# A change to a kernel

A Trainium2 kernel in raw Bass. Each change is traced through the code before it is run; then its result is given, and at the end why.

## The inputs

From the reference program:

~~~python
kernel_name = 'mk_xattn_seq_d2_seqx_r4_06a0a1'
~~~

The reference program's inputs, by name, type and shape:

~~~text
x: float32 [8, 100, 512]
ctx_2048: float32 [8, 361, 512]
mask_BxS2_bf1: bool [8, 361]
L0_xattn_ln1_scale: float32 [512]
L0_xattn_ln1_offset: float32 [512]
L0_xattn_wq1: float32 [512, 2048]
L0_xattn_bq1: float32 [2048]
L0_xattn_wk1: float32 [512, 2048]
L0_xattn_bk1: float32 [2048]
L0_xattn_wv1: float32 [512, 2048]
L0_xattn_bv1: float32 [2048]
L0_xattn_wo1: float32 [2048, 512]
L0_xattn_bo1: float32 [512]
L0_xattn_bias_k1: float32 [1, 1, 16, 128]
L0_xattn_bias_v1: float32 [1, 1, 16, 128]
L0_xattn_ln2_scale: float32 [512]
L0_xattn_ln2_offset: float32 [512]
L0_xattn_wq2: float32 [512, 2048]
L0_xattn_bq2: float32 [2048]
L0_xattn_wk2: float32 [512, 2048]
L0_xattn_bk2: float32 [2048]
L0_xattn_wv2: float32 [512, 2048]
L0_xattn_bv2: float32 [2048]
L0_xattn_wo2: float32 [2048, 512]
L0_xattn_bo2: float32 [512]
L0_xattn_bias_k2: float32 [1, 1, 16, 128]
L0_xattn_bias_v2: float32 [1, 1, 16, 128]
L0_xattn_ln_mlp_scale: float32 [512]
L0_xattn_ln_mlp_offset: float32 [512]
L0_xattn_w_fc1: float32 [512, 2048]
L0_xattn_b_fc1: float32 [2048]
L0_xattn_w_fc2: float32 [2048, 512]
L0_xattn_b_fc2: float32 [512]
L1_xattn_ln1_w: float32 [512]
L1_xattn_ln1_b: float32 [512]
L1_xattn_q_w: float32 [512, 512]
L1_xattn_q_b: float32 [512]
L1_xattn_k_w: float32 [512, 512]
L1_xattn_k_b: float32 [512]
L1_xattn_v_w: float32 [512, 512]
L1_xattn_v_b: float32 [512]
L1_xattn_cproj_w: float32 [512, 512]
L1_xattn_cproj_b: float32 [512]
L1_xattn_ln2_w: float32 [512]
L1_xattn_ln2_b: float32 [512]
L1_xattn_fc_w: float32 [512, 2048]
L1_xattn_fc_b: float32 [2048]
L1_xattn_proj_w: float32 [2048, 512]
L1_xattn_proj_b: float32 [512]
~~~

## The kernel

This version passes the check below. Parts that the changes do not touch are left out, as marked.

~~~python
import itertools
from contextlib import ExitStack
import concourse.bass as bass
from concourse import mybir
ALU = mybir.AluOpType
ACT = mybir.ActivationFunctionType
F32 = mybir.dt.float32
F32R = mybir.dt.float32r
U8 = mybir.dt.uint8
P = 128
BATCH, LQ, LK, D = 8, 100, 361, 512
NB = BATCH // 2
ROWS = NB * LQ
LT = LK + 1
DC = D // P
TC = 3
TK = [P, P, LT - 2 * P]
PW = TC * P
HEADS = 16
# ... lines 20 to 29 left out
NG = 12
MAXH = 6
BROWS = MAXH * LQ
LAG = 2
LAG1 = 3
PB = 3
# ... lines 36 to 52 left out
def column_table():
    at, n = {}, 0
    for name, rows in COLUMNS:
        at[name] = n
        n += rows
    return at
def stage_of(G):
    return (G // 3) % 2, (G // 3) // 2
def heads(G):
    return GROUP_HEADS[G % 3] if 0 <= G < NG else 0
def first_head(G):
    return FIRST_HEAD[G % 3]
def tile_rows(G):
    return TILE_ROWS[heads(G)]
def tiles_of(G):
    return heads(G) * LQ // tile_rows(G)
def passes(G):
    return 1 if heads(G) == 5 else 2
def pass_columns(G, k):
    width = heads(G) * LQ // passes(G)
    return k * width, (k + 1) * width
TILES = [(G, b, j) for G in range(NG) for b in range(NB) for j in range(tiles_of(G))]
TILE = {tile: n for n, tile in enumerate(TILES)}
UNITS = [(G, b, c, k) for G in range(NG) for b in range(NB) for c in range(DC) for k in range(passes(G))]
UNIT = {unit: n for n, unit in enumerate(UNITS)}
NT, NU = len(TILES), len(UNITS)
NH = sum(heads(G) for G in range(NG))
def last_tile(G, b=NB - 1):
    return TILE[G, b, tiles_of(G) - 1] + 1
def last_unit(G, b=NB - 1, c=DC - 1):
    return UNIT[G, b, c, passes(G) - 1] + 1
# ... lines 84 to 102 stand in the diff
PROJ = [projections(G) for G in range(NG + 1)]
PROJ_OUT = []
for items_ in PROJ:
    for kind_, G_, h_ in items_:
        if kind_ in "qv":
            PROJ_OUT.append((kind_, G_, h_, 0))
        elif kind_ == "k":
            PROJ_OUT += [(kind_, G_, h_, c_) for c_ in range(DC)]
PROJ_AT = {key: n for n, key in enumerate(PROJ_OUT)}
PROJ_HIGH = list(itertools.accumulate(key[0] != "v" for key in PROJ_OUT))
HEAD_AT = {("v", G, h): sum(heads(g) for g in range(G)) + h for G in range(NG) for h in range(heads(G))}
# ... lines 114 to 126 left out
RAW_GROUPS = [0, 3]
# ... lines 128 to 136 left out
def job_list():
    jobs = [(-1, n, item) for n, item in enumerate(item for items in PROJ for item in items if item[0] != "e")]
    def add(due, *key):
# ... lines 140 to 162 left out
FIRST_JOB = [sum(len([1 for item in items if item[0] != "e"]) for items in PROJ[:G]) for G in range(NG + 2)]
# ... lines 164 to 173 left out
MASK_DUE = [296, 297] + [T_ATT1 + 4 * (b - 1) + 1 for b in range(2, BATCH)]
def build(nc, T, out):
# ... lines 176 to 178 left out
             ("L1_xattn_ln2_w", "L1_xattn_ln2_b")]
    mlp = [("L0_xattn_b_fc1", "L0_xattn_b_fc2", ACT.Gelu),
# ... lines 181 to 186 stand in the diff
        def sb(name, shape, dt, at=None, skip=0):
            size = 4 if dt != U8 else 1
            for s in shape[1:]:
                size *= s
            if at is None:
                where = place["next"]
                place["next"] += (size + 31) // 32 * 32
            else:
                where = at + skip
            place[name] = where
            assert where + size <= 229344, (name, where + size)
            return nc.alloc_sbuf_tensor_at(name, shape, dt, offset=where)
        QU = sb("QU", [P, 2, DC, NB * BROWS], F32R)
        pT = sb("pT", [P, 2, 2, TC * BROWS], F32R)
        p0_all = sb("p0_all", [P, NB, BROWS], F32)
        ctxN = sb("ctxN", [P, DC, 2, PW], F32R)
        hT0 = sb("hT", [P, 2, DC * ROWS], F32R)
        xT = sb("xT", [P, 2, DC * ROWS], F32)
        mring = sb("mring", [P, MS, 2, D], F32R)
# ... lines 206 to 217 stand in the diff
        mean_w = sb("mean_w", [P, P], F32)
        extra_v = sb("extra_v", [P, 2, HEADS], F32)
        stat = sb("stat", [P, 16], F32)
        nmax, denom, rden, eps = stat[:, 0:4], stat[:, 4:8], stat[:, 8:12], stat[:, 12:13]
        ctxT_raw = sb("ctxT_raw", [P, 2, 2, TRA], F32, place["ctxT"])
        ctxN_raw = sb("ctxN_raw", [P, DC, 2, PW], F32, place["ctxN"])
        qT = sb("qT", [P, 2, NB * BROWS], F32R, place["pT"])
        v_parts = sb("v_parts", [P, 2, 2, ROWS], F32R, place["pT"], 19200)
# ... lines 226 to 235 left out
        w1 = sb("w1", [P, 4, 2, D], F32R, place["ctxN"] - 4096)
        w1_raw = sb("w1_raw", [P, 4, 2, D], F32, place["ctxN"] - 4096)
        mask_u8 = sb("mask_u8", [P, 2, 364], U8, place["p0_all"], 3200)
        q3 = sb("q3", [3 * HD1, 2, HG, 4 * LQ], F32R, place["QU"])
        k3 = sb("k3", [3 * HD1, 2, HG, LT], F32R, place["QU"], 12800)
        v1 = sb("v1", [P, 2, 2, TC * D], F32R, place["QU"], 25600)
        kw = sb("kw", [P, 4, 2, D], F32R, place["QU"], 50176)
        kw_raw = sb("kw_raw", [P, 4, 2, D], F32, place["QU"], 50176)
# ... lines 244 to 250 stand in the diff
        M_BANK, N_BANK, E_BANK = 5, 0, 3
        T_BANK = [4, 5]
        U_BANK = [6, 7]
        O_BANK = [4, 5, 6, 7]
        ACC = [2, 3, 4, 7]
# ... lines 256 to 260 left out
        def sem(name):
            return ctx.enter_context(nc.semaphore(name))
        S.cols_in = sem("cols_in")
        S.ident_cleared = sem("ident_cleared")
# ... lines 265 to 270 stand in the diff
        S.w_hi = sem("w_hi")
        S.wb_hi = sem("wb_hi")
        S.w_ready = sem("w_ready")
        S.proj_mm = sem("proj_mm")
# ... lines 275 to 287 stand in the diff
        S.o_mm = sem("o_mm")
        S.nm_ready = sem("nm_ready")
        S.exp_ready = sem("exp_ready")
        S.rden_ready = sem("rden_ready")
        S.p_ready = sem("p_ready")
        S.pt_hi = sem("pt_hi")
        S.pt_lo = sem("pt_lo")
        S.p0_copied = sem("p0_copied")
        S.u_hi = sem("u_hi")
        S.u_lo = sem("u_lo")
        S.v_hi = sem("v_hi")
        S.v_lo = sem("v_lo")
        S.x_add = sem("x_add")
        S.ln_sum = sem("ln_sum")
        S.ln_mean = sem("ln_mean")
        S.ln_cent = sem("ln_cent")
        S.ln_sq = sem("ln_sq")
        S.ln_ss = sem("ln_ss")
        S.ln_var = sem("ln_var")
        S.ln_std = sem("ln_std")
        S.ln_rstd = sem("ln_rstd")
        S.ln_cs = sem("ln_cs")
        S.ln_y = sem("ln_y")
        S.ln_hi = sem("ln_hi")
        S.ln_lo = sem("ln_lo")
        S.up_mm = sem("up_mm")
        S.dn_mm = sem("dn_mm")
        S.m_mm = sem("m_mm")
        S.m_gelu = sem("m_gelu")
        S.m_hi = sem("m_hi")
        S.m_lo = sem("m_lo")
        S.m_add = sem("m_add")
        S.q1_mm = sem("q1_mm")
        S.q1_hi = sem("q1_hi")
        S.q1_lo = sem("q1_lo")
        S.mask_a = sem("mask_a")
        S.mask_ready = sem("mask_ready")
        S.k1_mm = sem("k1_mm")
        S.k1_hi = sem("k1_hi")
        S.k1_lo = sem("k1_lo")
        S.v1_mm = sem("v1_mm")
        S.v1_hi = sem("v1_hi")
        S.v1_lo = sem("v1_lo")
        S.s1_mm = sem("s1_mm")
        S.nm1_ready = sem("nm1_ready")
        S.exp1_ready = sem("exp1_ready")
        S.rden1_ready = sem("rden1_ready")
        S.p1_ready = sem("p1_ready")
        S.p1_act = sem("p1_act")
        S.t1_mm = sem("t1_mm")
        S.pt1_hi = sem("pt1_hi")
        S.pt1_lo = sem("pt1_lo")
        S.a_mm = sem("a_mm")
        S.y_hi = sem("y_hi")
        S.y_lo = sem("y_lo")
        S.at_in = sem("at_in")
        S.k1_out = [sem(f"k1_out{k}") for k in range(2)]
        S.k3_in = [sem(f"k3_in{k}") for k in range(2)]
        S.k1w_in = sem("k1w_in")
        S.k1w_hi = sem("k1w_hi")
        S.k1w_lo = sem("k1w_lo")
        S.v1w_in = sem("v1w_in")
        S.v1w_hi = sem("v1w_hi")
        S.v1w_lo = sem("v1w_lo")
        S.c_mm = sem("c_mm")
        S.c_add = sem("c_add")
        S.cT_hi = sem("cT_hi")
        S.cT_lo = sem("cT_lo")
        S.cN_hi = sem("cN_hi")
        S.cN_lo = sem("cN_lo")
        S.cN_last = sem("cN_last")
        S.x0_in = [sem(f"x0_in{k}") for k in range(2)]
        S.table_a = sem("table_a")
        S.x_in = [sem(f"x_in{k}") for k in range(2)]
        S.w_in = [sem(f"w_in{k}") for k in range(STAGE)]
# ... lines 363 to 368 stand in the diff
        S.qm_in = [sem(f"qm_in{k}") for k in range(2)]
        S.out_saved = [sem(f"out_saved{k}") for k in range(2)]
        def f32(ap):
            return ap.bitcast(F32)
        def two(t):
            return [t[:, p_] for p_ in range(2)]
# ... lines 375 to 402 left out
        def hT_c(hT, p_, c):
            return hT[:, p_, c * ROWS:(c + 1) * ROWS]
# ... lines 405 to 408 left out
        def qu_head(p_, c, h):
            return by_batch(QU[:, p_, c])[:, :, h * LQ:(h + 1) * LQ]
        def q_head(p_, h):
# ... lines 412 to 417 stand in the diff
            return pT[:, b % 2, p_].rearrange("p (t n) -> p t n", t=TC)[:, :, j * tile_rows(G):(j + 1) * tile_rows(G)]
        def turned_from(n):
            return bank[T_BANK[n % 2]][:, 0:TC * tile_rows(TILES[n][0])].rearrange("p (t n) -> p t n", t=TC)
        def sum_bank(G, b, c, k):
            first, last = pass_columns(G, k)
            return bank[U_BANK[UNIT[G, b, c, k] % 2]][:, 0:last - first]
        def sum_part(G, b, c, k, p_):
            first, last = pass_columns(G, k)
# ... lines 426 to 428 left out
        def p_rows(t, h):
# ... lines 430 to 432 left out
        def head_col(name, G, h):
            layer = stage_of(G)[1]
# ... lines 435 to 475 left out
        CPROJ_BANK = [1, 6]
# ... lines 477 to 499 left out
        def _(sp):
# ... lines 501 to 507 left out
            def save_ctxT(i):
                sp.wait_ge(S.cT_lo, 2 * SAVED.index(i) + 2)
                for p_ in range(2):
                    sp.dma_start(c_dram[batch_of(i), :, p_], f32(ctxT[:, i % 2, p_, :])).then_inc(S.ctx_saved[i % 2], 16)
            def load_ctxT(i):
                if i >= 2:
                    before = i - 2
                    if before < NB * NG:
                        sp.wait_ge(S.s_mm, last_tile(before // NB, before % NB))
                        if before in SAVED:
                            sp.wait_ge(S.ctx_saved[before % 2], 32 * (SAVED.index(before) // 2 + 1))
                    else:
                        sp.wait_ge(S.k1_mm, 4 * (before - NB * NG) + 4)
                        sp.wait_ge(S.v1_mm, TC * (before - NB * NG) + TC)
# ... lines 522 to 525 left out
                batch = batch_of(i) if i < NB * NG else i - NB * NG
                sp.wait_ge(S.ctx_saved[batch % 2], 32 * (batch // 2 + 1))
                for p_ in range(2):
                    sp.dma_start(f32(ctxT[:, i % 2, p_, :]), c_dram[batch, :, p_]).then_inc(S.ctxT_in[i % 2], 16)
            def load_ctxN(G, b, c):
                if b:
                    sp.wait_ge(S.u_mm, last_unit(G, b - 1, c))
                elif G:
# ... lines 534 to 546 stand in the diff
                for p_ in range(2):
                    k = qs_of(Q)[0]
                    sp.dma_start(q_dram[half * NB:(half + 1) * NB, :, p_, j, :].rearrange("b p n -> p b n"),
                                 f32(qs[k][:, p_, :]).rearrange("p (b n) -> p b n", b=NB)).then_inc(S.qs_out[k], 16)
            def load_q(b):
# ... lines 552 to 555 left out
                else:
                    sp.wait_ge(S.s1_mm, HEADS * (b - 1))
# ... lines 558 to 582 left out
            def load_values_weight():
                sp.wait_ge(S.proj_done, len(PROJ_OUT))
# ... lines 585 to 592 left out
            def load_mask(b):
                if b < 2:
                    sp.wait_ge(S.proj_done, len(PROJ_OUT))
# ... lines 596 to 611 left out
            load_jobs(STAGE + MS)
            for c in range(DC):
                load_ctxN(0, 0, c)
# ... lines 615 to 620 stand in the diff
                    break
                n = tiles_of(G)
                for i in range(group_steps(G)):
                    if G in RAW_GROUPS and i in (0, 1):
                        save_ctxT(NB * G + i)
                    if G in RAW_GROUPS and i in (2 * n, 3 * n):
# ... lines 627 to 634 stand in the diff
                        elif k == passes(G) - 1 and G < NG - 1:
                            load_ctxN(G + 1, 0, c)
            for F in range(NF):
# ... lines 638 to 683 left out
        def _(pool):
            nc.gpsimd.memset(ident[:], 0.0).then_inc(S.ident_cleared, 1)
# ... lines 686 to 701 stand in the diff
                    pool.wait_ge(S.u_mm, NU)
                elif kind == "1c" and key[1] == 1:
                    pool.wait_ge(S.v1_mm, BATCH * TC)
                elif M_AT[key] >= MS:
                    pool.wait_ge(*released(IN_M[M_AT[key] - MS]))
            def split(j):
# ... lines 708 to 713 left out
                else:
                    place_free(key)
                    nc.gpsimd.tensor_scalar(hi, src, 1.0, 1.0, ALU.mult, ALU.mult).then_inc(S.w_hi, 1)
                    pool.wait_ge(S.w_hi, POOL_HIGH[j])
                nc.gpsimd.tensor_tensor(lo, src, f32(hi), ALU.subtract).then_inc(S.w_ready, 1)
            def convert_mask(b):
                if b < 2:
                    pool.wait_ge(S.proj_done, len(PROJ_OUT))
                else:
                    pool.wait_ge(S.nm1_ready, HEADS * (b - 1))
# ... lines 724 to 728 left out
                nc.gpsimd.tensor_scalar(mask, mask, -1.0, FMAX, ALU.add, ALU.mult).then_inc(S.mask_ready, 1)
# ... lines 730 to 778 left out
            extra = [(due, 3, convert_mask, b) for b, due in enumerate(MASK_DUE)]
# ... lines 780 to 791 left out
        def _(pe):
            def split_mms(dst, parts_l, parts_r, first, last):
                order = [(0, 0), (0, 1), (1, 0)]
                for k, (a, b) in enumerate(order):
                    mm = pe.matmul(dst, parts_l[a], parts_r[b], start=first and k == 0,
# ... lines 797 to 803 left out
            def first_mean():
                for c in range(DC):
                    pe.wait_ge(S.x0_in[c // 2], 16)
                    mm = pe.matmul(bank[M_BANK][:, 0:ROWS], mean_w[:], x_c(0, c), start=c == 0, stop=c == DC - 1)
                mm.then_inc(S.ln_mean, 1)
            def first_var():
                for c in range(DC):
                    pe.wait_ge(S.ln_sq, c + 1)
                    mm = pe.matmul(bank[T_BANK[0]][:, 0:ROWS], mean_w[:], ln_q[0][:, c, :], start=c == 0, stop=c == DC - 1)
# ... lines 813 to 822 left out
            def proj_bank_free(key):
                n = PROJ_AT[key]
                if n >= 3:
                    pe.wait_ge(S.proj_done, n - 2)
            def queries(G, h):
                key = ("q", G, h)
                tile_ready(key)
                if h == 0 and G:
                    pe.wait_ge(S.nm_ready, last_tile(G - 1))
# ... lines 832 to 835 left out
                for c in range(DC):
# ... lines 837 to 839 left out
                    mm = split_mms(proj_bank(("q", G, h, 0)), w_cols(key, c), [hT_c(hT0, 0, c), hT_c(hT0, 1, c)],
                                   c == 0, c == DC - 1)
                mm.then_inc(S.proj_mm, 1)
            def fold(G, h):
                key = ("k", G, h)
                tile_ready(key)
                pe.wait_ge(S.proj_done, PROJ_AT["q", G, h, 0] + 1)
                for c in range(DC):
# ... lines 848 to 867 stand in the diff
                if j == 0:
                    if loaded_raw(i):
# ... lines 870 to 872 left out
                if b == 0:
                    pe.wait_ge(S.proj_done, PROJ_AT["k", G, j + 1, DC - 1] + 1)
                    if j == 0:
                        pe.wait_ge(S.proj_done, proj_after(G))
                pe.wait_ge(S.e_put, n + 1)
                first, last = tile_columns(G, b, j)
                for c in range(DC):
                    mm = split_mms(bank[2 + n % 2][0:tile_rows(G), 2:LT + 2], [QU[:, p_, c, first:last] for p_ in range(2)],
                                   ctxT_c(i, c), c == 0, c == DC - 1)
                mm.then_inc(S.s_mm, 1)
            def turn(n):
                G, b, j = TILES[n]
                size = tile_rows(G)
# ... lines 886 to 890 left out
                for t in range(TC):
                    mm = pe.transpose(bank[T_BANK[n % 2]][:, t * size:(t + 1) * size],
                                      prob[0:size, n % PB, t * P:(t + 1) * P], ident[0:size, 0:size])
                mm.then_inc(S.t_mm, 1)
            def value_sums(G, b, c, k):
                un = UNIT[G, b, c, k]
                first, last = pass_columns(G, k)
                if c == 0 and k == 0:
                    pe.wait_ge(S.pt_lo, last_tile(G, b))
# ... lines 900 to 908 left out
                for t in range(TC):
                    K = TK[t]
                    mm = split_mms(sum_bank(G, b, c, k), [ctxN[0:K, c, p_, t * P:(t + 1) * P] for p_ in range(2)],
# ... lines 912 to 914 left out
            def values(G, h):
# ... lines 916 to 920 left out
                for c in range(DC):
                    mm = split_mms(proj_bank(("v", G, h, 0)), w_cols(key, c), [qu_head(p_, c, h) for p_ in range(2)],
                                   c == 0, c == DC - 1)
                mm.then_inc(S.proj_mm, 1)
            def project(G, h):
                key = ("o", G, h)
                tile_ready(key)
                last = h == heads(G) - 1
# ... lines 929 to 931 left out
                for c in range(DC):
                    mm = split_mms(bank[O_BANK[c]][:, 0:ROWS], w_cols(key, c), two(v_parts[:, v_slot(G, h)]),
# ... lines 934 to 937 left out
            def up(f):
# ... lines 939 to 956 left out
                for c in range(DC):
                    mm = split_mms(up_bank(f), w_cols(key, c), [hT_c(hT, 0, c), hT_c(hT, 1, c)],
                                   c == 0, c == DC - 1)
                mm.then_inc(S.up_mm, 1)
            def down(f):
# ... lines 962 to 973 left out
                for c in range(DC):
                    mm = split_mms(bank[ACC[c]][:, 0:ROWS], w_cols(key, c), gelu_parts(f),
# ... lines 976 to 979 left out
            def queries1(Q):
# ... lines 981 to 989 left out
                for c in range(DC):
                    mm = split_mms(q1_bank(Q), w_cols(key, c), [hT_c(hT0, 0, c), hT_c(hT0, 1, c)], c == 0, c == DC - 1)
                mm.then_inc(S.q1_mm, 1)
            def values1(b, t, chunks):
# ... lines 994 to 1004 left out
                for c in chunks:
                    mm = split_mms(v1_bank(b, t)[0:TK[t], :], ctxT_c(i, c, t * P, t * P + TK[t]),
# ... lines 1007 to 1009 left out
            def keys1(s, chunks):
# ... lines 1011 to 1022 left out
                for c in chunks:
                    w = [kw[:, j, p_, c * P:(c + 1) * P] for p_ in range(2)]
                    mm = split_mms(bank[K1_BANK][:, 0:LT], w, ctxT_c(i, c), c == 0, c == DC - 1)
# ... lines 1026 to 1040 left out
            def turn1(u):
# ... lines 1042 to 1047 left out
                for t in range(TC):
                    mm = pe.transpose(bank[T1_BANK[u % 2]][:, t * LQ:(t + 1) * LQ], prob1[0:LQ, u % PB, t * P:(t + 1) * P],
                                      ident[0:LQ, 0:LQ])
                mm.then_inc(S.t1_mm, 1)
            def value_sums1(s, t):
                b, j = divmod(s, 4)
                K = TK[t]
# ... lines 1055 to 1061 left out
                mm = split_mms(bank[A1_BANK][:, 0:ROWS],
# ... lines 1063 to 1065 left out
                if t == TC - 1:
                    mm.then_inc(S.a_mm, 1)
            def project1(half, c):
# ... lines 1069 to 1078 left out
                for j in range(4):
                    mm = split_mms(bank[CPROJ_BANK[half]][:, 0:ROWS], w_cols(("1c", half, j), c),
                                   [attnT[half][:, p_, j * ROWS:(j + 1) * ROWS] for p_ in range(2)], j == 0, j == 3)
                mm.then_inc(S.c_mm, 1)
# ... lines 1083 to 1086 left out
            for G in range(NG + 1):
                for kind, g, h in PROJ[G]:
                    if G == NG and (kind, h) == ("o", MAXH - 1):
                        up(0)
                    if kind == "q":
                        queries(g, h)
# ... lines 1093 to 1099 stand in the diff
                        project(g, h)
                if G == NG:
                    up(1)
                    break
                n = NB * tiles_of(G)
                for i in range(group_steps(G)):
                    if i < n:
                        logits(TILE[G, 0, 0] + i)
# ... lines 1108 to 1169 left out
        def _(act):
            def high(dst, src, bias=0.0):
                return nc.scalar.activation(dst, src, ACT.Identity, bias=bias)
# ... lines 1173 to 1187 left out
            def norm_high(li, chunks=range(DC)):
                k = norm_buffer(li)
                for c in chunks:
                    act.wait_ge(S.ln_y, DC * li + c + 1)
                    high(hT_c(HT[k], 0, c), ln_c[k][:, c, :], col_c(norm_cols(li)[1], c)).then_inc(S.ln_hi, 1)
            def query_high(G, h):
                act.wait_ge(S.proj_mm, PROJ_AT["q", G, h, 0] + 1)
                high(q_head(0, h), by_batch(proj_bank(("q", G, h, 0))), head_col("bq", G, h)).then_inc(S.proj_hi, 1)
            def fold_high(G, h, c):
                act.wait_ge(S.proj_mm, PROJ_AT["k", G, h, c] + 1)
                high(qu_head(0, c, h), by_batch(proj_bank(("k", G, h, c)))).then_inc(S.proj_hi, 1)
            def turned_high(n):
# ... lines 1200 to 1210 stand in the diff
                x, k = prob[0:size, n % PB, 0:LT], n % PB
                nc.scalar.activation(x, x, ACT.Exp, scale=-1.0, bias=nmax[0:size, k:k + 1],
                                     accum_out=denom[0:size, k:k + 1]).then_inc(S.exp_ready, 1)
            def value_sum_high(G, b, c, k):
                act.wait_ge(S.u_mm, UNIT[G, b, c, k] + 1)
                high(sum_part(G, b, c, k, 0), sum_bank(G, b, c, k)).then_inc(S.u_hi, 1)
            def value_high(G, h):
                act.wait_ge(S.proj_done, PROJ_AT["v", G, h, 0] + 1)
# ... lines 1219 to 1221 left out
                high(v_parts[:, k, 0, :], tmp[:, k, :], head_col("bv", G, h)).then_inc(S.v_hi, 1)
            def gelu_high(f):
# ... lines 1224 to 1236 left out
                high(gelu_parts(f)[0], g).then_inc(S.m_hi, 1)
            def tile_high(key):
# ... lines 1239 to 1242 left out
                high(place_of(key)[0], stage[:, j % STAGE, :]).then_inc(S.wb_hi, 1)
# ... lines 1244 to 1281 left out
            def value_weight_high(j):
                act.wait_ge(S.v1w_in, 64)
                high(w1[:, j, 0, :], w1_raw[:, j, 1, :]).then_inc(S.v1w_hi, 1)
            def key_weight_high(j):
                act.wait_ge(S.k1w_in, 64)
                high(kw[:, j, 0, :], kw_raw[:, j, 1, :]).then_inc(S.k1w_hi, 1)
            def context_high(i):
                act.wait_ge(*context_in(i))
                for k in range(2):
                    a = slice(k * HALF_T, (k + 1) * HALF_T)
                    high(ctxT[:, i % 2, 0, a], ctxT_raw[:, i % 2, 1, a]).then_inc(S.cT_hi, 1)
            def natural_high(G, b, c):
                act.wait_ge(S.ctxN_in[c], 16 * (NB * G + b + 1))
                high(ctxN[:, c, 0, :], ctxN_raw[:, c, 1, :]).then_inc(S.cN_hi, 1)
# ... lines 1296 to 1305 left out
            for G in range(NG + 1):
                j = FIRST_JOB[G]
                for kind, g, h in PROJ[G]:
                    if G == NG and (kind, h) == ("o", MAXH - 1):
# ... lines 1310 to 1312 left out
                    elif kind == "k":
                        for c in range(DC):
                            fold_high(g, h, c)
# ... lines 1316 to 1321 stand in the diff
                    k = j - FIRST_JOB[G]
                    if G < NG and k in (5, 6, 7, 8):
                        natural_high(G, 0, k - 5)
                    if G in RAW_GROUPS and k in (3, 4):
                        context_high(NB * G + k - 3)
                    j += 1
                if G == NG:
# ... lines 1329 to 1425 left out
        def _(dve):
# ... lines 1427 to 1447 left out
            def norm_centre(li, chunks=range(DC)):
# ... lines 1449 to 1452 left out
                for c in chunks:
                    nc.vector.tensor_tensor(ln_c[k][:, c, :], x_c(norm_half(li), c), ln_bank(li), ALU.subtract).then_inc(S.ln_cent, 1)
            def norm_square_sum(li):
# ... lines 1456 to 1458 left out
                nc.vector.tensor_tensor(dst, ln_q[k][:, 0, :], ln_q[k][:, 1, :], ALU.add).then_inc(S.ln_ss, 1)
                for c in (2, 3):
                    dve.wait_ge(S.ln_sq, DC * li + c + 1)
                    dve.wait_ge(S.ln_ss, 3 * li + c - 4)
                    nc.vector.tensor_tensor(dst, dst, ln_q[k][:, c, :], ALU.add).then_inc(S.ln_ss, 1)
# ... lines 1464 to 1468 left out
            def norm_scale(li, chunks=range(DC)):
                k = norm_buffer(li)
                dve.wait_ge(S.ln_rstd, 2 * li + 2)
                for c in chunks:
                    y = ln_c[k][:, c, :]
                    nc.vector.scalar_tensor_tensor(out=y, in0=y, scalar=col_c(norm_cols(li)[0], c),
                                                   in1=lnb[:, 1, :], op0=ALU.mult, op1=ALU.mult).then_inc(S.ln_y, 1)
# ... lines 1476 to 1481 left out
            def query_low(G, h):
                key = ("q", G, h, 0)
                dve.wait_ge(S.proj_hi, PROJ_HIGH[PROJ_AT[key]])
                low(q_head(1, h), by_batch(proj_bank(key)), head_col("bq", G, h), q_head(0, h)).then_inc(S.proj_done, 1)
            def fold_low(G, h, c):
# ... lines 1487 to 1507 stand in the diff
                size, at = tile_rows(G), n - TILE[G, 0, 0]
                dve.wait_ge(S.e_ready, G + 1)
                if at < 2:
# ... lines 1511 to 1513 left out
                nc.vector.tensor_copy(bank[2 + n % 2][0:size, 1:2], e_col[0:size, at:at + 1]).then_inc(S.e_put, 1)
            def maximum(n):
                k, size = n % PB, tile_rows(TILES[n][0])
                dve.wait_ge(S.s_mm, n + 1)
                dve.wait_ge(S.e_put, n + 1)
                if n >= PB:
                    dve.wait_ge(S.t_mm, n - PB + 1)
# ... lines 1521 to 1536 stand in the diff
                rest(sum_part(G, b, c, k, 1), sum_bank(G, b, c, k), sum_part(G, b, c, k, 0)).then_inc(S.u_lo, 1)
            def value_add(G, h):
                layer, at = stage_of(G)[1], HEAD_AT["v", G, h]
                dve.wait_ge(S.proj_mm, PROJ_AT["v", G, h, 0] + 1)
                if h == 0:
                    for b in range(NB):
                        dve.wait_ge(S.p0_in[b], 16 * (G + 1))
                if at >= 2:
                    dve.wait_ge(S.v_lo, at - 1)
                k = first_head(G) + h
                nc.vector.scalar_tensor_tensor(
                    out=by_batch(tmp[:, v_slot(G, h), :]), in0=p0_all[:, :, h * LQ:(h + 1) * LQ],
                    scalar=extra_v[:, layer, k:k + 1], in1=by_batch(proj_bank(("v", G, h, 0))),
                    op0=ALU.mult, op1=ALU.add).then_inc(S.proj_done, 1)
# ... lines 1551 to 1554 left out
            def projected(G, c):
                half, layer = stage_of(G)
                if c < DC - 1:
                    dve.wait_ge(S.oc_mm, (DC - 1) * G + c + 1)
                else:
                    dve.wait_ge(S.o_mm, HEAD_AT["v", G, heads(G) - 1] + 1)
# ... lines 1561 to 1598 left out
            def inverse1(u):
                k = u % PB
                dve.wait_ge(S.exp1_ready, u + 1)
                nc.vector.reciprocal(rden[0:LQ, k:k + 1], denom[0:LQ, k:k + 1]).then_inc(S.rden1_ready, 1)
            def normalise1(u):
# ... lines 1604 to 1606 left out
                nc.vector.tensor_scalar(x, x, rden[0:LQ, k:k + 1], None, ALU.mult).then_inc(S.p1_ready, 1)
# ... lines 1608 to 1622 left out
            def projected1(half, c):
                dve.wait_ge(S.c_mm, DC * half + c + 1)
                add_to_x(half, c, bank[CPROJ_BANK[half]][:, 0:ROWS], "L1_xattn_cproj_b").then_inc(S.c_add, 1)
            def context_low(i):
                for k in range(2):
                    a = slice(k * HALF_T, (k + 1) * HALF_T)
                    dve.wait_ge(S.cT_hi, 2 * SAVED.index(i) + k + 1)
                    rest(ctxT[:, i % 2, 1, a], ctxT_raw[:, i % 2, 1, a], ctxT[:, i % 2, 0, a]).then_inc(S.cT_lo, 1)
            def natural_low(G, b, c):
                dve.wait_ge(S.cN_hi, 16 * G + DC * b + c + 1)
                rest(ctxN[:, c, 1, :], ctxN_raw[:, c, 1, :], ctxN[:, c, 0, :]).then_inc(S.cN_last, 1)
# ... lines 1634 to 1641 stand in the diff
                raw = extra_raw[:, layer, :]
# ... lines 1643 to 1652 stand in the diff
            dve.wait_ge(S.extra_ready, 4)
            dve.wait_ge(S.prob_cleared, 1)
            norm_scale(0)
            norm_low(0)
            for G in range(NG + 1):
                k = 0
                late = None
                for kind, g, h in PROJ[G]:
                    if G == NG and (kind, h) == ("o", MAXH - 1):
                        gelu_low(0)
                    if kind == "q":
                        query_low(g, h)
# ... lines 1665 to 1672 stand in the diff
                        value_low(*late)
                    late = (g, h) if kind == "v" else None
                    if (kind, h) == ("o", heads(G - 1) - 1):
                        for c in range(DC):
                            projected(g, c)
                    if G in RAW_GROUPS and k in (3, 4):
                        context_low(NB * G + k - 3)
                    k += kind != "e"
                if G == NG:
# ... lines 1682 to 1687 stand in the diff
                    if i < n:
                        maximum(first + i)
                    if i + 2 < n:
                        put_extra(first + i + 2)
                    if LAG <= i < n + LAG:
                        turned_low(first + i - LAG)
# ... lines 1694 to 1793 left out
def kernel(**inputs):
# ... lines 1795 to 1798 left out
    def column_tiles(w):
        rows, width = w.shape
# ... lines 1801 to 1836 left out
~~~

## The check

Each version is built for the chip and then run in the instruction-level simulator with its race detector on. The run must end, and the outputs must be finite and agree with the reference within bounds. A version can fail by a data race, a semaphore race, a deadlock, NaN or inf, wrong values, a read of memory that it has not written, or a refusal by the build. The simulator fills memory that was never written with NaN and refuses most reads of bytes that still belong to an earlier tile.

## Change 1, to the kernel above

~~~diff
--- before.py
+++ after.py
@@ -84,19 +84,22 @@
 def projections(G):
     now, before = heads(G), heads(G - 1)
     items = []
-    if now:
-        items.append(("q", G, 0))
+    extra = 0
+    for h in range(now):
+        items.append(("q", G, h))
+        if h >= 2:
+            items.append(("e", G, extra))
+            extra += 1
     if before:
         items.append(("v", G - 1, 0))
+    while extra < now:
+        items.append(("e", G, extra))
+        extra += 1
     for s in range(max(now, before)):
-        if s + 1 < now:
-            items.append(("q", G, s + 1))
+        if s + 1 < before:
+            items.append(("v", G - 1, s + 1))
         if s < now:
             items.append(("k", G, s))
-        if s == now - 1:
-            items.append(("e", G, 0))
-        if s + 1 < before:
-            items.append(("v", G - 1, s + 1))
         if s < before:
             items.append(("o", G - 1, s))
     return items
@@ -181,6 +184,8 @@
            ("L1_xattn_fc_b", "L1_xattn_proj_b", ACT.Gelu_apprx_tanh)]
     k_dram = nc.dram_tensor("k_parts", [NS, P, 2, LT], F32, kind="Internal").ap()
     c_dram = nc.dram_tensor("c_parts", [BATCH, P, 2, TRA], F32, kind="Internal").ap()
+    p_dram = nc.dram_tensor("p_rows", [NB * NG, BROWS], F32, kind="Internal").ap()
+    e_dram = nc.dram_tensor("e_rows", [NG, 2, NB * BROWS], F32, kind="Internal").ap()
     q_dram = nc.dram_tensor("q_parts", [BATCH, P, 2, 4, LQ], F32, kind="Internal").ap()
     with ExitStack() as ctx:
         place = {"next": 16512}
@@ -206,12 +211,12 @@
         stage = sb("stage", [P, STAGE, D], F32)
         ctxT = sb("ctxT", [P, 2, 2, TRA], F32R)
         prob = sb("prob", [P, PB, PW], F32)
-        p0_row = sb("p0_row", [1, BROWS], F32)
-        extra_k = sb("extra_k", [P, 2, HEADS, 2], F32R)
+        e_rows = sb("e_rows", [P, ROWS], F32)
+        strip = sb("strip", [P, 2 * MAXH * 2 * HEADS + 10], F32R)
         extra_raw = sb("extra_raw", [P, 2, HEADS], F32)
-        mask4 = sb("mask4", [P, 2, 5, 4], F32)
-        e_part = sb("e_part", [P, 20, 4], F32)
+        e_part = sb("e_part", [P, 2, 20], F32)
         e_col = sb("e_col", [P, 20], F32)
+        p0_col = sb("p0_col", [P, 20], F32)
         lnb = sb("lnb", [P, 2, ROWS], F32)
         cols = sb("cols", [P, NCOL], F32)
         ident = sb("ident", [P, P], F32)
@@ -244,7 +249,7 @@
         kT = sb("kT", [P, 2, 2, LT], F32R, place["QU"], 66560)
         pT1 = sb("pT1", [P, 2, 2, TC * ROWS], F32R, place["pT"])
         prob1 = sb("prob1", [P, PB, PW], F32, place["prob"])
-        mask_off = sb("mask_off", [P, 2, LT], F32, place["p0_row"])
+        mask_off = sb("mask_off", [P, 2, LT], F32, place["e_rows"])
         qs = [sb("qs0", [P, 2, ROWS], F32R, place["lnb"]), sb("qs1", [P, 2, ROWS], F32R, place["QU"], 72352)]
         attnT, heads_out = [hT1, hT0], qs[1]
         bank = [ctx.enter_context(nc.psum_tensor(f"bank{i}", [P, 512], F32)) for i in range(8)]
@@ -265,6 +270,7 @@
         S.ident_ready = sem("ident_ready")
         S.mean_ready = sem("mean_ready")
         S.prob_cleared = sem("prob_cleared")
+        S.strip_cleared = sem("strip_cleared")
         S.extra_a = sem("extra_a")
         S.extra_ready = sem("extra_ready")
         S.eps_ready = sem("eps_ready")
@@ -275,13 +281,12 @@
         S.proj_hi = sem("proj_hi")
         S.proj_done = sem("proj_done")
         S.e_mm = sem("e_mm")
-        S.e_masked = sem("e_masked")
-        S.e_half = sem("e_half")
+        S.e_copied = sem("e_copied")
+        S.e_out = sem("e_out")
+        S.e_in = sem("e_in")
         S.e_ready = sem("e_ready")
         S.e_put = sem("e_put")
         S.oc_mm = sem("oc_mm")
-        S.mask4_set = sem("mask4_set")
-        S.mask4_ready = sem("mask4_ready")
         S.s_mm = sem("s_mm")
         S.t_mm = sem("t_mm")
         S.u_mm = sem("u_mm")
@@ -363,6 +368,7 @@
         S.ctxT_in = [sem(f"ctxT_in{k}") for k in range(2)]
         S.ctx_saved = [sem(f"ctx_saved{k}") for k in range(2)]
         S.ctxN_in = [sem(f"ctxN_in{k}") for k in range(DC)]
+        S.p0_out = [sem(f"p0_out{b}") for b in range(NB)]
         S.p0_in = [sem(f"p0_in{b}") for b in range(NB)]
         S.mask_in = [sem(f"mask_in{k}") for k in range(2)]
         S.qs_out = [sem(f"qs_out{k}") for k in range(2)]
@@ -412,6 +418,10 @@
             return by_batch(qT[:, p_])[:, :, h * LQ:(h + 1) * LQ]
         def tile_columns(G, b, j):
             return b * BROWS + j * tile_rows(G), b * BROWS + (j + 1) * tile_rows(G)
+        def extra_strip(G, h):
+            layer, n = stage_of(G)[1], 2 * MAXH
+            at = n * (layer * HEADS + first_head(G) + h) + MAXH - 1 - h
+            return strip[:, at:at + n]
         def proj_bank(key):
             return bank[PROJ_AT[key] % 3][:, 0:ROWS]
         def turned_to(G, b, j, p_):
@@ -534,13 +544,35 @@
                     sp.wait_ge(S.u_mm, last_unit(G - 1, NB - 1, c))
                 sp.dma_start(ctxN_raw[:, c, 1, :], T["ctx"][stage_of(G)[0] * NB + b, :, c * PW:(c + 1) * PW])\
                     .then_inc(S.ctxN_in[c], 16)
+            def save_p0(G, b):
+                size, n = tile_rows(G), tiles_of(G)
+                sp.wait_ge(S.p0_copied, last_tile(G, b))
+                sp.dma_start(p_dram[NB * G + b, 0:size * n].rearrange("(j r) -> r j", r=size),
+                             p0_col[0:size, b * n:(b + 1) * n], allow_slow_non_contiguous=True).then_inc(S.p0_out[b], 16)
             def spread_p0(G, b):
-                sp.wait_ge(S.p0_copied, last_tile(G, b))
+                sp.wait_ge(S.p0_out[b], 16 * (G + 1))
                 if G >= 1:
                     sp.wait_ge(S.proj_done, PROJ_AT["v", G - 1, heads(G - 1) - 1, 0] + 1)
                 width = heads(G) * LQ
-                sp.dma_start(p0_all[:, b, 0:width], p0_row[0:1, 0:width].rearrange("p (o n) -> p o n", o=1)
-                             .broadcast_to([1, P, width])).then_inc(S.p0_in[b], 16)
+                sp.dma_start(p0_all[:, b, 0:width], p_dram[NB * G + b:NB * G + b + 1, 0:width]
+                             .broadcast_to([P, width])).then_inc(S.p0_in[b], 16)
+            def save_e(G):
+                n = heads(G)
+                sp.wait_ge(S.e_copied, G + 1)
+                for k in range(2):
+                    sp.dma_start(e_dram[G, k, 0:n * ROWS].rearrange("(b h q) -> h b q", b=NB, h=n),
+                                 e_rows[k * MAXH:k * MAXH + n, :].rearrange("h (b q) -> h b q", b=NB))\
+                        .then_inc(S.e_out, 16)
+            def load_e(G):
+                size = tile_rows(G)
+                sp.wait_ge(S.e_out, 32 * (G + 1))
+                if G:
+                    sp.wait_ge(S.e_ready, G)
+                for k in range(2):
+                    sp.dma_start(e_part[0:size, k, 0:NB * tiles_of(G)],
+                                 e_dram[G, k, 0:heads(G) * ROWS].rearrange("(t r) -> r t", r=size),
+                                 allow_slow_non_contiguous=True)\
+                        .then_inc(S.e_in, 16)
             def save_q(Q):
                 half, j = divmod(Q, 4)
                 sp.wait_ge(S.q1_lo, Q + 1)
@@ -615,6 +647,10 @@
             for G in range(NG + 1):
                 for j in range(FIRST_JOB[G], FIRST_JOB[G + 1]):
                     load_jobs(j + 1 + MS + STAGE)
+                    if G < NG and j - FIRST_JOB[G] == heads(G) + 1:
+                        save_e(G)
+                    if G < NG and j - FIRST_JOB[G] == heads(G) + 3:
+                        load_e(G)
                     if G == 0 and j == 5:
                         sp.dma_start(xT[:, 1], T["x"][1]).then_inc(S.x_in[1], 16)
                 if G == NG:
@@ -627,8 +663,10 @@
                         save_ctxT(NB * G + i // n)
                     if i < NB * n and i % n == n - 1:
                         load_ctxT(NB * G + i // n + 2)
-                    if i >= LAG and i - LAG < NB * n and (i - LAG) % n == n - 1:
-                        spread_p0(G, (i - LAG) // n)
+                    if i < NB * n and i % n == n - 1:
+                        save_p0(G, i // n)
+                    if i >= 2 and i - 2 < NB * n and (i - 2) % n == n - 1:
+                        spread_p0(G, (i - 2) // n)
                     for b, c, k in sums_at(G, i):
                         if k == passes(G) - 1 and b < NB - 1:
                             load_ctxN(G, b + 1, c)
@@ -686,16 +724,6 @@
             pool.wait_ge(S.ident_cleared, 1)
             nc.gpsimd.affine_select(out=ident[:], in_=ident[:], compare_op=ALU.not_equal, fill=1.0, base=0,
                                     pattern=[[-1, P]], channel_multiplier=1).then_inc(S.ident_ready, 1)
-            first, second = slice(0, 2), slice(2, 4)
-            for k, (size, n) in enumerate(((125, 4), (120, 5))):
-                nc.gpsimd.memset(mask4[:, k, 0:n, :], 1.0).then_inc(S.mask4_set, 1)
-                pool.wait_ge(S.mask4_set, k + 1)
-                nc.gpsimd.affine_select(out=mask4[:, k, 0:n, first], in_=mask4[:, k, 0:n, first],
-                                        compare_op=ALU.is_gt, fill=0.0, base=LQ, pattern=[[LQ - size, n], [0, 2]],
-                                        channel_multiplier=-1).then_inc(S.mask4_ready, 1)
-                nc.gpsimd.affine_select(out=mask4[:, k, 0:n, second], in_=mask4[:, k, 0:n, second],
-                                        compare_op=ALU.is_ge, fill=0.0, base=-LQ, pattern=[[size - LQ, n], [0, 2]],
-                                        channel_multiplier=1).then_inc(S.mask4_ready, 1)
             def place_free(key):
                 kind = key[0]
                 if key in (("a", 1), ("b", 0), ("a", 2)):
@@ -848,20 +876,15 @@
                     proj_bank_free(("k", G, h, c))
                     split_mms(proj_bank(("k", G, h, c)), w_cols(key, c), [q_head(p_, h) for p_ in range(2)],
                               True, True).then_inc(S.proj_mm, 1)
-            def extra_logits(G):
+            def extra_logits(G, h):
                 pe.wait_ge(S.extra_ready, 4)
-                pe.wait_ge(S.proj_done, PROJ_AT["q", G, heads(G) - 1, 0] + 1)
-                layer, n = stage_of(G)[1], tiles_of(G)
-                for b in range(NB):
-                    for j in range(n):
-                        first, last = tile_columns(G, b, j)
-                        h = first_head(G) + j
-                        at = 4 * (b * n + j)
-                        for p_ in range(2):
-                            mm = pe.matmul(bank[E_BANK][0:tile_rows(G), at:at + 4], qT[:, p_, first:last],
-                                           extra_k[:, layer, h:h + 2, :].rearrange("p h k -> p (h k)"),
-                                           start=p_ == 0, stop=p_ == 1)
-                mm.then_inc(S.e_mm, 1)
+                pe.wait_ge(S.proj_done, PROJ_AT["q", G, h, 0] + 1)
+                for p_ in range(2):
+                    mm = pe.matmul(bank[E_BANK][0:2 * MAXH, 0:ROWS].rearrange("p (b n) -> p b n", b=NB),
+                                   extra_strip(G, h), q_head(p_, h),
+                                   start=h == 0 and p_ == 0, stop=h == heads(G) - 1 and p_ == 1)
+                if h == heads(G) - 1:
+                    mm.then_inc(S.e_mm, 1)
             def logits(n):
                 G, b, j = TILES[n]
                 i = NB * G + b
@@ -1093,7 +1116,7 @@
                     elif kind == "k":
                         fold(g, h)
                     elif kind == "e":
-                        extra_logits(g)
+                        extra_logits(g, h)
                     elif kind == "v":
                         values(g, h)
                     else:
@@ -1200,11 +1223,11 @@
                 G, b, j = TILES[n]
                 act.wait_ge(S.t_mm, n + 1)
                 high(turned_to(G, b, j, 0), turned_from(n)).then_inc(S.pt_hi, 1)
-                if j == 0 and NB * G + b:
-                    before = NB * G + b - 1
-                    act.wait_ge(S.p0_in[before % NB], 16 * (before // NB + 1))
-                size = tile_rows(G)
-                high(p0_row[0:1, j * size:(j + 1) * size], bank[T_BANK[n % 2]][0:1, 0:size]).then_inc(S.p0_copied, 1)
+            def extra_copy(G):
+                act.wait_ge(S.e_mm, G + 1)
+                if G:
+                    act.wait_ge(S.e_out, 32 * G)
+                high(e_rows[0:2 * MAXH, :], bank[E_BANK][0:2 * MAXH, 0:ROWS]).then_inc(S.e_copied, 1)
             def exponent(n):
                 act.wait_ge(S.nm_ready, n + 1)
                 size = tile_rows(TILES[n][0])
@@ -1316,6 +1339,8 @@
                     elif kind == "v":
                         value_high(g, h)
                     if kind == "e":
+                        if h == heads(g) - 1:
+                            extra_copy(g)
                         continue
                     if by_scalar(JOBS[j + MS][1]):
                         tile_high(JOBS[j + MS][1])
@@ -1487,21 +1512,10 @@
                 key = ("k", G, h, c)
                 dve.wait_ge(S.proj_hi, PROJ_HIGH[PROJ_AT[key]])
                 rest(qu_head(1, c, h), by_batch(proj_bank(key)), qu_head(0, c, h)).then_inc(S.proj_done, 1)
-            def extra_select(G):
-                n, size = tiles_of(G), tile_rows(G)
-                dve.wait_ge(S.e_mm, G + 1)
-                if G == 0:
-                    dve.wait_ge(S.mask4_ready, 4)
-                masked = e_part[0:size, 0:NB * n, :]
-                nc.vector.tensor_tensor(masked.rearrange("p (b n) k -> p b (n k)", b=NB),
-                                        bank[E_BANK][0:size, 0:4 * NB * n].rearrange("p (b n) -> p b n", b=NB),
-                                        mask4[0:size, n - 4, 0:n, :].rearrange("p (o n) k -> p o (n k)", o=1)
-                                        .broadcast_to([size, NB, 4 * n]), ALU.mult).then_inc(S.e_masked, 1)
-                dve.wait_ge(S.e_masked, G + 1)
-                nc.vector.tensor_tensor(masked[:, :, 0:2], masked[:, :, 0:2], masked[:, :, 2:4], ALU.add)\
-                    .then_inc(S.e_half, 1)
-                dve.wait_ge(S.e_half, G + 1)
-                nc.vector.tensor_tensor(e_col[0:size, 0:NB * n], masked[:, :, 0], masked[:, :, 1], ALU.add)\
+            def extra_add(G):
+                n, size = NB * tiles_of(G), tile_rows(G)
+                dve.wait_ge(S.e_in, 32 * (G + 1))
+                nc.vector.tensor_tensor(e_col[0:size, 0:n], e_part[0:size, 0, 0:n], e_part[0:size, 1, 0:n], ALU.add)\
                     .then_inc(S.e_ready, 1)
             def put_extra(n):
                 G = TILES[n][0]
@@ -1521,16 +1535,23 @@
                 nc.vector.tensor_scalar(prob[0:size, k, 0:LT], bank[2 + n % 2][0:size, 1:LT + 1], -SCALE0, None,
                                         ALU.mult, ALU.min, accum_out=nmax[0:size, k:k + 1]).then_inc(S.nm_ready, 1)
             def normalise(n):
-                k, size = n % PB, tile_rows(TILES[n][0])
+                G, b, j = TILES[n]
+                k, size = n % PB, tile_rows(G)
                 dve.wait_ge(S.exp_ready, n + 1)
                 nc.vector.reciprocal(rden[0:size, k:k + 1], denom[0:size, k:k + 1]).then_inc(S.rden_ready, 1)
                 dve.wait_ge(S.rden_ready, n + 1)
                 x = prob[0:size, k, 0:LT]
+                at = n - TILE[G, 0, 0]
+                if b == 0 and j == 0 and G:
+                    for k_ in range(NB):
+                        dve.wait_ge(S.p0_out[k_], 16 * G)
+                nc.vector.tensor_scalar(p0_col[0:size, at:at + 1], x[:, 0:1], rden[0:size, k:k + 1], None, ALU.mult)\
+                    .then_inc(S.p0_copied, 1)
+                dve.wait_ge(S.p0_copied, n + 1)
                 nc.vector.tensor_scalar(x, x, rden[0:size, k:k + 1], None, ALU.mult).then_inc(S.p_ready, 1)
             def turned_low(n):
                 G, b, j = TILES[n]
                 dve.wait_ge(S.pt_hi, n + 1)
-                dve.wait_ge(S.p0_copied, n + 1)
                 rest(turned_to(G, b, j, 1), turned_from(n), turned_to(G, b, j, 0)).then_inc(S.pt_lo, 1)
             def value_sum_low(G, b, c, k):
                 dve.wait_ge(S.u_hi, UNIT[G, b, c, k] + 1)
@@ -1634,8 +1655,10 @@
             nc.vector.memset(mean_w[:], 1.0 / D).then_inc(S.mean_ready, 1)
             nc.vector.memset(eps, EPS).then_inc(S.eps_ready, 1)
             nc.vector.memset(prob[:], 0.0).then_inc(S.prob_cleared, 1)
+            nc.vector.memset(f32(strip[:]), 0.0).then_inc(S.strip_cleared, 1)
             norm_centre(0)
             dve.wait_ge(S.cols_in, 16)
+            dve.wait_ge(S.strip_cleared, 1)
             for layer in range(2):
                 bias_k, bk = col[f"L0_xattn_bias_k{layer + 1}"], col[f"L0_xattn_bk{layer + 1}"]
                 bias_v, bv = col[f"L0_xattn_bias_v{layer + 1}"], col[f"L0_xattn_bv{layer + 1}"]
@@ -1643,10 +1666,11 @@
                 nc.vector.tensor_tensor(raw, cols[:, bias_k:bias_k + HEADS], cols[:, bk:bk + HEADS], ALU.subtract)\
                     .then_inc(S.extra_a, 1)
                 dve.wait_ge(S.extra_a, 1 + 2 * layer)
-                nc.vector.tensor_copy(extra_k[:, layer, :, 0], raw).then_inc(S.extra_a, 1)
+                high, lower = (strip[:, MAXH * (2 * HEADS * layer + k + 1) - 1:][:, 0:2 * MAXH * (HEADS - 1) + 1:2 * MAXH]
+                               for k in range(2))
+                nc.vector.tensor_copy(high, raw).then_inc(S.extra_a, 1)
                 dve.wait_ge(S.extra_a, 2 + 2 * layer)
-                nc.vector.tensor_tensor(extra_k[:, layer, :, 1], raw, f32(extra_k[:, layer, :, 0]), ALU.subtract)\
-                    .then_inc(S.extra_ready, 1)
+                nc.vector.tensor_tensor(lower, raw, f32(high), ALU.subtract).then_inc(S.extra_ready, 1)
                 nc.vector.tensor_tensor(extra_v[:, layer, :], cols[:, bias_v:bias_v + HEADS],
                                         cols[:, bv:bv + HEADS], ALU.subtract).then_inc(S.extra_ready, 1)
             norm_rstd(0)
@@ -1665,8 +1689,6 @@
                     elif kind == "k":
                         for c in range(DC):
                             fold_low(g, h, c)
-                    elif kind == "e":
-                        extra_select(g)
                     elif kind == "v":
                         value_add(g, h)
                     if late is not None:
@@ -1682,6 +1704,7 @@
                     gelu_low(1)
                     break
                 first, n = TILE[G, 0, 0], NB * tiles_of(G)
+                extra_add(G)
                 put_extra(first)
                 put_extra(first + 1)
                 for i in range(group_steps(G)):
~~~

### Trace

1. The diff, in order.
- `projections`: all `q` first, one `e` per head, `v0`, remaining `e`, then `v(s+1), k(s), o(s)`.
- DRAM `p_dram`, `e_dram` added.
- SBUF: `p0_row`, `extra_k`, `mask4` go; `e_rows`, `strip`, `p0_col` come; `e_part` is reshaped; `mask_off` moves to `e_rows`.
- Semaphores: `e_masked`, `e_half`, `mask4_*` go; `strip_cleared`, `e_copied`, `e_out`, `e_in`, `p0_out[4]` come.
- SP: `save_p0`, `spread_p0` from DRAM, `save_e`, `load_e`.
- Pool: mask building goes.
- PE: `extra_logits(G, h)` accumulates in bank 3.
- ACT: the row copy of p0 goes, `extra_copy` comes.
- DVE: `extra_add`, p0 column in `normalise`, strip fill; `turned_low` loses a wait.

2. Space. Removed: 2400 + 256 + 160 + 320 = 3136 bytes. Added: 1600 + 1600 (1576 padded) + 160 + 96 = 3456. Growth is 320 bytes; `MS`, `STAGE` and `NCOL` are left out, so no total can be formed. `mask_off` needs 2·362·4 = 2896 bytes and now covers `e_rows` and most of `strip`. Could it be written while these live? `convert_mask` waits `proj_done >= len(PROJ_OUT)`. The last `value_add` follows `extra_add(11)` on DVE, which waited `e_in >= 384`, behind `e_out`, `e_copied` and the last `e_mm`. Both regions are dead by then.

3. Strip geometry. Head m (0 to 31 over layers) has its high part at 12m+5 (`MAXH*(k+1)-1`, k=0) and low part at 12m+11; layer 1 starts at 197 = 192+5. The window starts at 12m+5−h, width 12, so high is row h and low row 6+h. Is a neighbour inside? The previous low is at 12m−1, below 12m+5−5; the next high is at 12m+17, above 12m+16. No. Last: m=31, start at most 377, end 389, width 394. The fill slice starts at 203 at most, and 203+180 = 383 fits. Zeros come from the memset, waited through `strip_cleared`; `extra_a` reaches 1,2,3,4 as waited; `extra_ready` reaches 4, which PE awaits.

4. Bank 3 accumulation. `start` is set only at h=0, p_=0, and each later matmul adds zeros to the other rows. Output is 12 rows × 400 fp32, one bank, one quadrant. The Trainium skill (PSUM page) says a start clears the whole bank in that quadrant, so does another group open there meanwhile? `proj_bank` is 0 to 2, values use it too, `o` uses 4 to 7. Bank 3 logits of the previous group are consumed: `queries(G,0)` waits `nm_ready >= last_tile(G-1)`. Each `e` waits `proj_done` for its query, issued earlier (`q0,q1,q2,e0,...`). The next bank 3 writer, `put_extra(first+1)`, follows `extra_add(G)`, hence after ACT's read. No collision.

5. The e round trip. ACT copies after `e_mm >= G+1`, and for G>0 after `e_out >= 32*G`, so `e_rows` is not overwritten under the save. Two DMAs add 32; every wait is for the full total, and the next pair cannot start before it. DRAM layout `(b h q)`: five heads give 500 per batch, 4 tiles of 125; `(t r) -> r t` gives 16 columns with t = 4b+j, as `put_extra` indexes. Six heads: 600 = 5·120, 20 columns. `load_e` waits `e_ready >= G` before reusing `e_part`. Writing `e_col` again comes after `maximum` waited every `e_put`, so its old readers have completed.

6. Can SP block the cycle? `save_e` sits at job heads+1, `load_e` at heads+3; the smallest PROJ[0] has ten jobs, so both occur. `e_copied` needs PE past q jobs and `v0`, all at local index ≤ heads and already loaded. ACT's tile conversion at the last `q` needs job heads−1+MS, while loading reached beyond heads+1+MS. The `x[1]` load at j=5 comes before `save_e`, at j=6 earliest. `extra_add` is after all DVE projection work, and PE items before it never await `e_ready`. No cycle appears.

7. The reordered items. Does `k(s)` overwrite QU before `v(s)` reads it? `v(s)` is issued earlier, now one place sooner, and ACT writes only after `proj_mm` of `k(s)`; the skill's TensorE page says MATMULs complete in program order. `v(s+1)` still follows `o(s-1)`, preserving the two-slot rotation. For `o(0)`, DVE's `value_low` of `v0` runs after the next item, an `e` or `v1`, both ahead of `o0`. With 5 now and 6 before, `v5` comes at s=4 and `o5` at s=5. With G=12 the order is `v0,v1,o0`, as before. DVE skips `e` cleanly, since no branch takes it.

8. The qT alias over pT: could early `q1..q5` writes hit a pT half still read? Even `q0` low at b=2 lies at byte 14400, inside the second half. All `value_sums` of G−1 are issued before PROJ[G] on PE; `proj_mm` therefore follows their completion. Extra reads of qT precede later turns on PE too.

9. The p0 path. `normalise` scales column 0 of `prob` by `rden` into `p0_col[:, at]`, then waits `p0_copied >= n+1` before the in-place scaling; `rden_ready` was awaited. Column 0 is the extra probability, the same value as transposed row 0. `at` runs 0 to 15 or 19 of 20 columns. First tile of G>0 waits all `p0_out[k_] >= 16*G`, so no saved column is overwritten. `save_p0` waits `last_tile(G,b)`, writes `(j r)` flat; `spread_p0` waits `16*(G+1)` and the last `v` of G−1 before touching `p0_all`. The spread range i−2 < NB·n equals the old one with LAG=2.

10. Removed waits. `turned_low` waited for ACT's second reader of the transposition bank; that reader is gone, and `pt_hi` still covers the remaining ACT read. ACT's `p0_in` wait protected `p0_row`, which no longer exists. `value_add` still awaits all four `p0_in`.

11. SP now waits for normalisation of tile i at step i, rather than a copied tile i−2. Does DVE reach it without later SP work? Context T for the batch was loaded two batches ahead. The DVE lines between are left out; printed `load_ctxN` calls serve batch b+1 after batch b's sums, so they do not feed this tile.

12. Legality: the 3-D output and `q_head` moving shape are both [.,4,100]. Partition 6 starts occur only in DMAs. The F32 memset through `f32(strip[:])` uses an element-aligned view. Semaphores grow by four net.

13. No fault was found. The riskiest new access is `strip`/`e_rows` under `mask_off`, closed by the `proj_done >= len(PROJ_OUT)` wait; next is `e_rows` reuse, closed by `e_out >= 32*G`. The residual doubt is the unformed space total. The forecast is a pass.

Verdict before the run: it passes the check (chance of passing: 84 in 100).

### Result

The version failed with a data race.

~~~text
RaceCondition: Single-core race (core 0)
READ(ctxT_raw_71) without proper synchronization with prior op WRITE(ctxT_57) which is DVE instruction #30, but this READ is only synchronized with DVE instructions through #27.
Prior Instruction I-24331 : DVE TensorTensor wait:S[cT_hi]>=1 out=[dt.float32r@ctxT_57_set+1448:[[5792, 128], [1, 724]]] in=[dt.float32@ctxT_raw_71_set+1448:[[5792, 128], [1, 724]], dt.float32@ctxT_57_set:[[5792, 128], [1, 724]]] op=AluOpType.subtract  update:S[cT_lo]++1
Current Instruction I-24337 : DVE TensorTensor wait:S[cT_hi]>=1 out=[dt.float32r@ctxT_57_set+1448:[[5792, 128], [1, 724]]] in=[dt.float32@ctxT_raw_71_set+1448:[[5792, 128], [1, 724]], dt.float32@ctxT_57_set:[[5792, 128], [1, 724]]] op=AluOpType.subtract  update:S[cT_lo]++1
~~~

## Trying a fix

Both printed instructions are DVE subtractions of `context_low(0)` with k=0: each waits `cT_hi` >= 1 and writes ctxT at +1448. The second reads as raw data the bytes that the first, DVE #30, replaced; it is ordered only through #27. In the DVE loop, `k += kind != "e"` keeps k unchanged on an `e`, yet the `context_low` test does not exclude `e`. The change's `projections` gives q0, q1, q2, e0, q3, e1, q4: e0 and q3 both see k=3, e1 and q4 both see k=4. Each split runs twice, in group 3 too, also spoiling the low part and inflating `cT_lo`. ACT's `continue` skips `e`. A repair must run the split once per job. A wait would leave the second subtraction, so the test is narrowed.

~~~diff
--- before.py
+++ after.py
@@ -1698,5 +1698,5 @@
                         for c in range(DC):
                             projected(g, c)
-                    if G in RAW_GROUPS and k in (3, 4):
+                    if kind != "e" and G in RAW_GROUPS and k in (3, 4):
                         context_low(NB * G + k - 3)
                     k += kind != "e"
~~~

`context_low` now runs once for each of the jobs 3 and 4 in groups 0 and 3, matching `context_high` on ACT, and `cT_lo` counts two per context again. No space, semaphore or wait is added. ACT reaches its split after the same job without needing the DVE split, so no cycle appears. The remaining risk is a second fault hidden by this early stop, in the e or p0 round trips or in a left-out line. Chance of passing: 85 in 100.

The patched version passed the check.

The run confirms that one `context_low` call per context removes the race, and no second fault showed; the patched version was not run on a chip. The patch cures the fault: the extra subtractions are gone, with no wait added and nothing of the change given up. One test covers both groups of `RAW_GROUPS`, and the printed code shows no other place to mend. The forecast's worry about the e and p0 round trips did not come true in the simulator.

## Why change 1 failed

Rule: on VectorE, a later read of bytes that an earlier instruction of the same engine wrote needs a wait that covers the write, or an explicit drain. The Trainium skill (VectorE page) states that the DRAIN after each op does not make a same-engine read-after-write safe, and that AWS's compiler treats one as needing a semaphore. The wait on ACT's `cT_hi` does not cover DVE #30.

Before the change, `e` came after the last `k` item, where `k` was far beyond 4, so the test never held on it.

A chip would be harmed: by the code, even an ordered second pass computes low − high, and `save_ctxT` could pass early on the inflated count.

The trace in hindsight. Step 7 went wrong: "DVE skips `e` cleanly, since no branch takes it." It checked only the `if/elif` chain and assumed that nothing else in the loop body ran for an `e`. The printed lines `if G in RAW_GROUPS and k in (3, 4):` and `k += kind != "e"` stand just below.

The contrast was printed as well: on ACT the `continue` for `e` stands above the same test. Step 10 checked waits but not how often `cT_lo` is incremented. Step 13's "No fault was found" falls with step 7; its forecast of a pass holds only for the patched version. The recounted space growth (320 bytes), strip offsets and net semaphore count (four) stand.

To carry over. When a change moves or multiplies items in a shared list, step each engine's loop through the first items with its counter values, and check that statements outside the kind branches, above all in-place updates, still fire for the intended items and as often as intended.
